# Two-layer graph network: cosine-gated attention, then masked multi-head attention, over graphs

A Trainium2 kernel in Tile, and a series of changes to it. Each change is traced through the code, then its result is given.

`fast_path` handles B graphs as a software pipeline: `period(i)` finishes layer 1 of graph i-1 (`b`), runs layer 0 of graph i (`g`), and projects graph i+1 (`nx`) while graph i+2 (`n2`) is normalised. The tensor engine writes every product into PSUM tiles of one tag, `bank`, with eight slots, and the scalar and vector engines read them out into SBUF tiles with one to six slots per tag. The large projections use seven block products per matrix, written as the generator `seven_products`, whose four steps `period` interleaves with other work. Tile derives the waits from tile accesses and gives a slot at a tile's first write, and the block runs under `tc.manual_schedule()`. Exponentials are taken without a maximum; `chk` collects sums and reciprocals, and `general_path` recomputes everything with a maximum if any is too large.

## The inputs

The reference program's inputs, by name, type and shape:

~~~text
x: float32 [64, 256, 512]
adj: bool [64, 256, 256]
L0_gnn_map_w: float32 [512, 512]
L0_gnn_map_b: float32 [512]
L0_gnn_q_w: float32 [512, 512]
L0_gnn_q_b: float32 [512]
L0_gnn_k_w: float32 [512, 512]
L0_gnn_k_b: float32 [512]
L0_gnn_gcn_map_w: float32 [512, 512]
L0_gnn_gcn_map_b: float32 [512]
L0_gnn_gcn_W: float32 [64, 64]
L1_gnn_Wq: float32 [512, 256]
L1_gnn_Wk: float32 [512, 256]
L1_gnn_Wv: float32 [512, 256]
L1_gnn_Wo: float32 [256, 512]
L1_gnn_bo: float32 [512]
~~~

## The kernel

This version passes the check below.

~~~python
from contextlib import ExitStack
import concourse.bass as bass
import concourse.tile as tile
from concourse import mybir
from concourse.masks import make_identity
from concourse._compat import with_exitstack
F32 = mybir.dt.float32
BF16 = mybir.dt.bfloat16
I32 = mybir.dt.int32
U8 = mybir.dt.uint8
AF = mybir.ActivationFunctionType
ALU = mybir.AluOpType
AX = mybir.AxisListType
BIG = 2.0 ** 100
LN_EPS = 1e-5
COS_EPS = 1e-8
THRESHOLD = 0.1
SUM_MAX = 2.0 ** 60
class Weights:
    BLOCKS = ((0, 0), (1, 0), (1, 1), (0, 1))
    def __init__(self, nc, const, a):
        P, D, DH = 128, a["x"].shape[2], 64
        self.nc, self.const, self.a = nc, const, a
        self.ident = const.tile([P, P], F32, name="ident")
        make_identity(nc, self.ident)
        self.wm, self.bm = self.load_seven("map_wT", "wm"), self.load_b("map_b", "bm")
        self.gt = const.tile([P, P], F32, name="gt")
        nc.vector.memset(self.gt, 0.0)
        for j in range(2):
            nc.scalar.dma_start(out=self.gt[j * DH:(j + 1) * DH, j * DH:(j + 1) * DH], in_=a["gcn_WT"])
        self.gb = const.tile([P, D // P], F32, name="gb")
        nc.scalar.dma_start(out=self.gb, in_=a["gcn_map_b"].rearrange("(c p) -> p c", p=P))
        self.ident_b = const.tile([P, P], BF16, name="ident_b")
        nc.vector.tensor_copy(self.ident_b, self.ident)
        self.ones = const.tile([P, DH], F32, name="ones")
        nc.vector.memset(self.ones, 1.0)
        self.blk32 = const.tile([P, 32], F32, name="blk32")
        nc.vector.memset(self.blk32, 0.0)
        self.sel = const.tile([P, 2, P], F32, name="sel")
        for j in range(2):
            nc.vector.memset(self.blk32[j * DH:(j + 1) * DH, j * 16:(j + 1) * 16], 1.0)
            for k in range(2):
                r = 32 * k + 16 * j
                nc.vector.tensor_add(self.sel[:, k, j * DH:(j + 1) * DH], self.ident[:, r:r + 1].to_broadcast([P, DH]),
                                     self.ident[:, r + DH:r + DH + 1].to_broadcast([P, DH]))
        self.two = const.tile([P, 2, 32], F32, name="two")
        nc.vector.memset(self.two, 0.0)
        for n in range(2):
            nc.vector.memset(self.two[:, n, n:n + 1], 1.0)
        self.wc = const.tile([P, 7, D // P // 2, D // 2], F32, name="wc")
        self.bc = const.tile([P, D], F32, name="bc")
    def load_w(self, key, name):
        ap = self.a[key]
        t = self.const.tile([128, ap.shape[0] // 128, ap.shape[1]], F32, name=name)
        self.nc.gpsimd.dma_start(out=t, in_=ap.rearrange("(c p) f -> p c f", p=128))
        return t
    def load_seven(self, key, name):
        ap = self.a[key]
        half = ap.shape[0] // 2
        t = self.const.tile([128, 7, half // 128, half], F32, name=name)
        for n, (i, j) in enumerate(self.BLOCKS):
            block = ap[i * half:(i + 1) * half, j * half:(j + 1) * half]
            self.nc.gpsimd.dma_start(out=t[:, n], in_=block.rearrange("(c p) f -> p c f", p=128))
        return t
    def finish_seven(self, t):
        sub = self.nc.vector.tensor_sub
        sub(t[:, 5], t[:, 2], t[:, 3])
        sub(t[:, 3], t[:, 3], t[:, 0])
        sub(t[:, 4], t[:, 2], t[:, 3])
        sub(t[:, 6], t[:, 1], t[:, 4])
    def load_b(self, key, name):
        ap = self.a[key]
        t = self.const.tile([128, ap.shape[0] // 128], F32, name=name)
        self.nc.scalar.dma_start(out=t, in_=ap.rearrange("(c p) -> p c", p=128))
        return t
    def load_rest(self):
        self.wq, self.bq = self.load_seven("q_wT", "wq"), self.load_b("q_b", "bq")
        self.wk, self.bk = self.load_seven("k_wT", "wk"), self.load_b("k_b", "bk")
        self.wv1 = self.load_w("Wv", "wv1")
        self.wq1, self.wk1 = self.load_w("Wq", "wq1"), self.load_w("Wk", "wk1")
        self.wo1 = self.load_w("Wo", "wo1")
        bo = self.a["bo"]
        self.bo_b = self.const.tile([128, bo.shape[0]], F32, name="bo_b")
        self.nc.gpsimd.dma_start(out=self.bo_b, in_=bass.AP(tensor=bo.tensor, offset=bo.offset,
                                                            ap=[[0, 128], [1, bo.shape[0]]]))
    def load_folded(self, gws):
        gw = self.a["gcn_map_w"].rearrange("(c p) f -> p c f", p=128)
        for k, t in enumerate(gws):
            self.nc.gpsimd.dma_start(out=t, in_=gw[:, 2 * k:2 * k + 2, :])
    def fold(self, gws, bank, put):
        nc, P = self.nc, 128
        NKC = self.gb.shape[1]
        for c in range(NKC):
            p = bank(f"p_wc{c}", [P, NKC * P])
            for k in range(NKC):
                nc.tensor.matmul(p[:, k * P:(k + 1) * P], gws[k // 2][:, k % 2, c * P:(c + 1) * P], self.gt,
                                 start=True, stop=True)
            put(c, p)
    def fold_bias(self, gbb, bank):
        nc, P = self.nc, 128
        NKC = self.gb.shape[1]
        nc.vector.tensor_copy(gbb, self.gb[:, :, None].to_broadcast([P, NKC, P]))
        p = bank("p_bc", [P, NKC * P])
        for k in range(NKC):
            nc.tensor.matmul(p[:, k * P:(k + 1) * P], gbb[:, k, :], self.gt, start=True, stop=True)
        nc.vector.tensor_copy(self.bc, p)
    def put_seven(self, c, p):
        i, k = divmod(c, self.wc.shape[2])
        half = self.wc.shape[3]
        for j in range(2):
            self.nc.vector.tensor_copy(self.wc[:, self.BLOCKS.index((i, j)), k, :], p[:, j * half:(j + 1) * half])
@with_exitstack
def fast_path(ctx, tc, a, w, chk, out):
    nc = tc.nc
    x, adj = a["x"], a["adj"]
    B, S, D = x.shape
    P, DH = 128, 64
    H0, NKC = D // DH, D // P
    INNER = a["Wq"].shape[1]
    NIC = INNER // P
    NT = S // P
    SCALE = DH ** -0.5
    io = ctx.enter_context(tc.tile_pool(name="io", bufs=4))
    sb2 = ctx.enter_context(tc.tile_pool(name="sb2", bufs=2))
    sb1 = ctx.enter_context(tc.tile_pool(name="sb1", bufs=1))
    small = ctx.enter_context(tc.tile_pool(name="small", bufs=4))
    ring = ctx.enter_context(tc.tile_pool(name="ring", bufs=8, space=bass.MemoryType.PSUM))
    x_t = x.rearrange("b (t p) d -> b p t d", p=P)
    adj_t = adj.rearrange("b (t p) c -> b p t c", p=P)
    out_t = out.rearrange("b (t p) d -> b p t d", p=P)
    def bank(name, shape=(P, 2, S), dtype=F32):
        return ring.tile(list(shape), dtype, tag="bank", name=name)
    class Graph:
        pass
    def load(i):
        g = Graph()
        g.i, g.last, g.e, g.d = i, i == B - 1, {}, {}
        g.xs = io.tile([P, NT, D], F32, tag="xs", name=f"xs{i}")
        nc.sync.dma_start(out=g.xs, in_=x_t[i])
        g.ad = io.tile([P, NT, S], U8, tag="ad", name=f"ad{i}", bufs=3)
        nc.sync.dma_start(out=g.ad, in_=adj_t[i])
        return g
    def moments(g, tag):
        st = small.tile([P, NT, 6], F32, tag="st", name=f"st{tag}")
        g.mv = small.tile([P, NT, 2], F32, tag="mv", name=f"mv{tag}")
        for t in range(NT):
            nc.vector.bn_stats(st[:, t, :], g.xs[:, t, :])
            nc.vector.bn_aggr(g.mv[:, t, :], st[:, t, :])
        g.rs = small.tile([P, NT], F32, tag="rs", name=f"rs{tag}")
        nc.vector.tensor_scalar_add(g.rs, g.mv[:, :, 1], LN_EPS)
    def deviations(g):
        nc.scalar.activation(g.rs, g.rs, AF.Sqrt)
        nc.vector.reciprocal(g.rs, g.rs)
    def normalized(g, tag):
        g.xn = []
        for t in range(NT):
            xn = sb2.tile([P, D], F32, tag="xn", name=f"xn{tag}_{t}")
            nc.vector.tensor_scalar(xn, g.xs[:, t, :], g.mv[:, t, 0:1], g.rs[:, t:t + 1],
                                    op0=ALU.subtract, op1=ALU.mult)
            g.xn.append(xn)
    def turned(g, tag):
        hT = sb1.tile([P, NKC, S], F32, tag="hT", name=f"hT{tag}")
        for t, xn in enumerate(g.xn):
            p = bank(f"p_t{tag}_{t}", [P, NKC, P])
            for c in range(NKC):
                nc.tensor.transpose(p[:, c, :], xn[:, c * P:(c + 1) * P], w.ident)
            nc.scalar.activation(hT[:, :, t * P:(t + 1) * P], p, AF.Relu)
        return hT
    def features_first(wt, src, ms, name):
        p = bank(name)
        nk = wt.shape[1]
        for n, m in enumerate(ms):
            for c in range(nk):
                nc.tensor.matmul(p[:, n, :], wt[:, c, m * P:(m + 1) * P], src[:, c, :],
                                 start=(c == 0), stop=(c == nk - 1))
        return p
    HC = NKC // 2
    def left_factors(src, tag, name):
        a = [src[:, HC * k:HC * (k + 1), t * P:(t + 1) * P] for t in range(2) for k in range(2)]
        ss = sb1.tile([P, 4, HC, P], F32, tag=tag, name=f"{tag}{name}")
        nc.gpsimd.tensor_add(ss[:, 0], a[2], a[3])
        nc.gpsimd.tensor_sub(ss[:, 1], ss[:, 0], a[0])
        nc.gpsimd.tensor_sub(ss[:, 2], a[0], a[2])
        nc.gpsimd.tensor_sub(ss[:, 3], a[1], ss[:, 1])
        return a + [ss[:, k] for k in range(4)]
    def seven_products(left, wt, bias, dst, name, tokens_first=False):
        a11, a12, a21, a22, s1, s2, s3, s4 = left
        opened = set()
        def product(p, region, block, src):
            for c in range(HC):
                if tokens_first:
                    nc.tensor.matmul(region, src[:, c, :], wt[:, block, c, :],
                                     start=p not in opened, stop=True, skip_group_check=True)
                    opened.add(p)
                    continue
                for f in range(HC):
                    nc.tensor.matmul(region[:, f, :], wt[:, block, c, f * P:(f + 1) * P], src[:, c, :],
                                     start=p not in opened, stop=True, skip_group_check=True)
                    opened.add(p)
        shape = [P, HC * P] if tokens_first else [P, HC, P]
        def biased(region, features, what):
            t = sb2.tile(shape, F32, tag=f"u{what}", name=f"u{what}{name}")
            if tokens_first:
                nc.vector.tensor_add(t, region, bias[:, features * HC * P:(features + 1) * HC * P])
                return t
            for f in range(HC):
                m = HC * features + f
                nc.scalar.activation(t[:, f, :], region[:, f, :], AF.Identity, bias=bias[:, m:m + 1])
            return t
        def out(tokens, features, x, y):
            if tokens_first:
                d = dst[:, tokens, HC * P * features:HC * P * (features + 1)]
            else:
                d = dst[:, HC * features:HC * (features + 1), tokens * P:(tokens + 1) * P]
            nc.vector.tensor_add(d, x, y)
        p24 = bank(f"{name}_24", [P, 2] + shape[1:])
        product("24", p24[:, 0], 1, a12)
        product("24", p24[:, 1], 6, a22)
        p2 = biased(p24[:, 0], 0, 2)
        p4 = biased(p24[:, 1], 0, 4)
        yield
        pz = bank(f"{name}_z", shape)
        product("z", pz, 0, a11)
        out(0, 0, pz, p2)
        p53 = bank(f"{name}_53", [P, 2] + shape[1:])
        product("53", p53[:, 0], 3, s1)
        product("53", p53[:, 1], 2, s4)
        p5 = biased(p53[:, 0], 1, 5)
        yield
        product("z", pz, 4, s2)
        u4 = sb2.tile(shape, F32, tag="uu", name=f"uu{name}")
        nc.vector.tensor_add(u4, pz, p5)
        out(0, 1, p53[:, 1], u4)
        yield
        product("z", pz, 5, s3)
        out(1, 1, pz, p5)
        out(1, 0, pz, p4)
        yield
    def edges(g):
        adb = sb1.tile([P, NT, S], BF16, tag="adb", name=f"adb{g.i}")
        nc.gpsimd.tensor_scalar(adb, g.ad, -1.0, 1.0, op0=ALU.mult, op1=ALU.add)
        g.keep = small.tile([P, NT], F32, tag="keep", name=f"keep{g.i}")
        nc.gpsimd.tensor_copy(g.keep, adb[:, :, 0])
        g.mask = sb2.tile([P, NT, S], BF16, tag="mask", name=f"mask{g.i}", bufs=3)
        for t in range(NT):
            nc.sync.dma_start_transpose(out=g.mask[:, :, t * P:(t + 1) * P], in_=adb[:, t, :])
    def mapped(g):
        g.mT = sb1.tile([P, NKC, S], F32, tag="mT", name=f"mT{g.i}")
        return seven_products(g.left_h, w.wm, w.bm, g.mT, f"p_m{g.i}")
    def squares(g):
        g.sq = sb1.tile([P, NKC, S], F32, tag="sq", name=f"sq{g.i}")
        for n in range(2):
            c = slice(2 * n, 2 * n + 2)
            nc.scalar.activation(g.sq[:, c, :], g.mT[:, c, :], AF.Square)
        g.left_m = left_factors(g.mT, "sm", g.i)
    def messages(g):
        g.sem = sb2.tile([P, NT, D], F32, tag="sem", name=f"sem{g.i}")
        return seven_products(g.left_h, w.wc, w.bc, g.sem, f"p_s{g.i}", tokens_first=True)
    def norms(g):
        p = bank(f"p_n{g.i}", [P, S])
        for c in range(NKC):
            nc.tensor.matmul(p[32 * c:32 * (c + 1), :], w.blk32, g.sq[:, c, :], start=True, stop=True)
        return p
    def lengths(g, p):
        g.rn = sb1.tile([P, S], F32, tag="rn", name=f"rn{g.i}")
        nc.vector.tensor_scalar_max(g.rn, p, COS_EPS * COS_EPS)
    def spread(g):
        ps = [bank(f"p_b{g.i}_{h}") for h in range(2)]
        for k in range(2):
            for h in range(2):
                r = slice(h * DH, (h + 1) * DH)
                nc.tensor.matmul(ps[h][:, k, :], w.sel[r, k, :], g.rn[r, :], start=True, stop=True)
        g.nT = sb1.tile([P, NKC, S], F32, tag="nT", name=f"nT{g.i}")
        for h in range(2):
            c = slice(2 * h, 2 * h + 2)
            nc.vector.tensor_mul(g.nT[:, c, :], g.mT[:, c, :], ps[h])
    def queries(g):
        g.qT = sb1.tile([P, NKC, S], F32, tag="qT", name=f"qT{g.i}")
        return seven_products(g.left_m, w.wq, w.bq, g.qT, f"p_q{g.i}")
    def keys(g):
        g.kT = sb1.tile([P, NKC, S], F32, tag="kT", name=f"kT{g.i}")
        return seven_products(g.left_m, w.wk, w.bk, g.kT, f"p_k{g.i}")
    def products(rows, cols, c, name):
        ps = [bank(f"{name}_{s}", [P, NT, S]) for s in range(2)]
        for j in range(NT):
            for s in range(2):
                h = slice(s * DH, (s + 1) * DH)
                nc.tensor.matmul(ps[s][:, j, :], rows[h, c, j * P:(j + 1) * P], cols[h, c, :], start=True, stop=True)
        return ps
    def exps(ps, name):
        e = sb2.tile([P, 2, NT * S], F32, tag="e", name=f"e{name}", bufs=6)
        for s, p in enumerate(ps):
            nc.scalar.activation(e[:, s, :], p.rearrange("p j q -> p (j q)"), AF.Exp, scale=SCALE)
        return e
    def masked(e, mask, edges):
        m = mask.rearrange("p j q -> p (j q)")[:, None, :].to_broadcast([P, 2, NT * S])
        if edges:
            nc.vector.scalar_tensor_tensor(e, m, 0.5, e, op0=ALU.is_lt, op1=ALU.mult)
        else:
            nc.vector.tensor_mul(e, e, m)
    def far(ps, e):
        for s, p in enumerate(ps):
            nc.vector.scalar_tensor_tensor(e[:, s, :], p.rearrange("p j q -> p (j q)"), THRESHOLD, e[:, s, :],
                                           op0=ALU.is_gt, op1=ALU.mult)
    def halves(e, name):
        d = sb2.tile([P, 2, S], F32, tag="d", name=f"d{name}", bufs=6)
        nc.gpsimd.tensor_add(d, e[:, :, :S], e[:, :, S:])
        return d
    def weighed(av, n, vs, q, h0):
        for j in range(NT):
            for s in range(2):
                nc.tensor.matmul(av[s * DH:(s + 1) * DH, n, :], vs[:, j, (h0 + s) * DH:(h0 + s + 1) * DH],
                                 q[:, s, j * S:(j + 1) * S], start=(j == 0), stop=(j == NT - 1))
    def far_off(g, c, co):
        far(co, g.e[c])
        if not g.last:
            for j in range(NT):
                nc.gpsimd.tensor_add(g.d[c], g.d[c], g.e[c][:, :, j * S:(j + 1) * S])
    def values(g, n):
        av = bank(f"av{g.i}_{n}")
        for c in (2 * n, 2 * n + 1):
            weighed(av, c - 2 * n, g.sem, g.e[c], 2 * c)
        nc.scalar.activation(g.avs[:, 2 * n:2 * n + 2, :], av, AF.Relu)
    def sums(g):
        sm = bank(f"sm{g.i}", [P, S])
        for n in range(2):
            for k in range(4):
                c, s = 2 * n + k // 2, k % 2
                parts = [g.d[c][:, s, :]]
                if g.last:
                    parts += [g.e[c][:, s, j * S:(j + 1) * S] for j in range(NT)]
                for m, part in enumerate(parts):
                    nc.tensor.matmul(sm[32 * k:32 * (k + 1), :], w.two[:, n, :], part,
                                     start=(n == 0 and m == 0), stop=(n == 1 and m == len(parts) - 1))
        nc.scalar.activation(g.sms, sm, AF.Copy, accum_out=chk[:, g.i, 0:1])
    def sums_back(g):
        rt = bank(f"rt{g.i}", [P, NT, P])
        for t in range(NT):
            nc.tensor.transpose(rt[:, t, :], g.sms[:, t * P:(t + 1) * P], w.ident)
        r = small.tile([P, NT, 2, 4], F32, tag="r", name=f"r{g.i}")
        nc.vector.reciprocal(r, rt.rearrange("p t (k n) -> p t n k", n=32)[:, :, :2, :])
        rc = small.tile([P, NT, 2, 4], F32, tag="rc", name=f"rc{g.i}")
        nc.scalar.activation(rc, r, AF.Copy, accum_out=chk[:, g.i, 1:2])
        g.rk = small.tile([P, NT, H0], F32, tag="rk", name=f"rk{g.i}")
        for t in range(NT):
            nc.vector.tensor_scalar_mul(g.rk[:, t, :], r[:, t].rearrange("p n k -> p (n k)"), g.keep[:, t:t + 1])
    def heads_back(g):
        for t in range(NT):
            p = bank(f"p_l{g.i}_{t}", [P, NKC, P])
            for c in range(NKC):
                nc.tensor.transpose(p[:, c, :], g.avs[:, c, t * P:(t + 1) * P], w.ident)
            o = sb2.tile([P, H0, DH], F32, tag="xn", name=f"o{g.i}_{t}")
            nc.vector.tensor_mul(o, p.rearrange("p c (h d) -> p (c h) d", d=DH),
                                 g.rk[:, t, :, None].to_broadcast([P, H0, DH]))
            nc.gpsimd.tensor_add(g.xs[:, t, :], g.xs[:, t, :], o.rearrange("p h d -> p (h d)"))
    def values1(b):
        av = bank(f"av1_{b.i}")
        for c in range(NIC):
            weighed(av, c, b.v, b.e1[c], 2 * c)
        b.avs1 = sb1.tile([P, NIC, S], F32, tag="avs1", name=f"avs1_{b.i}")
        nc.scalar.copy(b.avs1, av)
    def sums1(b):
        zb = bank(f"zb{b.i}")
        for c in range(NIC):
            for s in range(2):
                parts = [b.e1[c][:, s, j * S:(j + 1) * S] for j in range(NT)] if b.last else [b.d1[c][:, s, :]]
                for m, part in enumerate(parts):
                    nc.tensor.matmul(zb[s * DH:(s + 1) * DH, c, :], w.ones, part,
                                     start=(m == 0), stop=(m == len(parts) - 1))
        b.z = sb1.tile([P, NIC, S], F32, tag="z", name=f"z{b.i}")
        nc.scalar.activation(b.z, zb, AF.Copy, accum_out=chk[:, b.i, 2:3])
    def divided(b):
        nc.vector.reciprocal(b.z, b.z)
        nc.vector.tensor_mul(b.avs1, b.avs1, b.z)
    def result(b, t):
        p = bank(f"p_o{b.i}_{t}", [P, D])
        for c in range(NIC):
            nc.tensor.matmul(p, b.avs1[:, c, t * P:(t + 1) * P], w.wo1[:, c, :], start=(c == 0), stop=(c == NIC - 1))
        nc.vector.tensor_add(b.xs[:, t, :], p, b.xs[:, t, :])
    def period(i):
        g = graphs.get(i) if i < B else None
        b, nx, n2 = graphs.get(i - 1), graphs.get(i + 1), graphs.get(i + 2)
        def off_edges(cs):
            for c in cs if g else ():
                masked(g.e[c], g.mask, edges=False)
                g.d[c] = halves(g.e[c], f"0_{i}_{c}")
        if nx:
            m, s = mapped(nx), messages(nx)
            next(m)
        if b:
            b.e1 = [exps(products(b.k1T, b.q1T, c, f"sc1_{b.i}_{c}"), f"1_{b.i}_{c}") for c in range(NIC)]
            for c in range(NIC):
                masked(b.e1[c], b.mask, edges=True)
            if not b.last:
                b.d1 = [halves(b.e1[c], f"1_{b.i}_{c}") for c in range(NIC)]
        if g:
            spread(g)
            for c in range(NKC):
                g.e[c] = exps(products(g.kT, g.qT, c, f"sc0_{i}_{c}"), f"0_{i}_{c}")
        off_edges((0, 1))
        if nx:
            next(m)
        off_edges((2,))
        if nx:
            next(m)
        off_edges((3,))
        if nx:
            next(s)
            next(m)
            squares(nx)
        if g:
            for c in range(NKC):
                far_off(g, c, products(g.nT, g.nT, c, f"co{i}_{c}"))
        if nx:
            q = queries(nx)
            for step in (q, q, s, q, s, q, s):
                next(step)
        if n2:
            edges(n2)
            moments(n2, f"0_{n2.i}")
        if b:
            values1(b)
            sums1(b)
            divided(b)
        if g:
            g.avs = sb1.tile([P, NKC, S], F32, tag="wide", name=f"avs{i}")
            g.sms = sb1.tile([P, S], F32, tag="sms", name=f"sms{i}")
            values(g, 0)
            values(g, 1)
            sums(g)
        if nx:
            p_n = norms(nx)
            k = keys(nx)
            next(k)
        if b:
            nc.scalar.activation(b.z, b.z, AF.Copy, accum_out=chk[:, b.i, 3:4])
        if g:
            sums_back(g)
            heads_back(g)
        if nx:
            next(k)
            lengths(nx, p_n)
        if g:
            moments(g, f"1_{i}")
        if nx:
            next(k)
        if g:
            deviations(g)
        if n2:
            deviations(n2)
        if g:
            normalized(g, f"1_{i}")
        if nx:
            nc.scalar.activation(nx.rn, nx.rn, AF.Sqrt)
        nc.scalar.activation(spare[:, 1:], spare[:, :1], AF.Exp)
        if b:
            for t in range(NT):
                result(b, t)
            nc.sync.dma_start(out=out_t[b.i], in_=b.xs)
        if i + 3 < B:
            graphs[i + 3] = load(i + 3)
        if g:
            hT = turned(g, f"1_{i}")
            for t in range(NT):
                nc.gpsimd.tensor_add(g.xs[:, t, :], g.xs[:, t, :], w.bo_b)
        if nx:
            next(k)
            nc.vector.reciprocal(nx.rn, nx.rn)
        if n2:
            normalized(n2, f"0_{n2.i}")
        if g:
            g.v = sb1.tile([P, NT, INNER], F32, tag="v", name=f"v{i}")
            p = bank(f"p_v{i}", [P, NT, INNER])
            for t in range(NT):
                for c in range(NKC):
                    nc.tensor.matmul(p[:, t, :], hT[:, c, t * P:(t + 1) * P], w.wv1[:, c, :],
                                     start=(c == 0), stop=(c == NKC - 1))
            nc.scalar.copy(g.v, p)
            g.q1T = sb1.tile([P, NIC, S], F32, tag="q1T", name=f"q1T{i}")
            g.k1T = sb1.tile([P, NIC, S], F32, tag="k1T", name=f"k1T{i}")
            nc.scalar.copy(g.q1T, features_first(w.wq1, hT, range(NIC), f"p_q1{i}"))
            nc.vector.tensor_copy(g.k1T, features_first(w.wk1, hT, range(NIC), f"p_k1{i}"))
        if n2:
            normal_input(n2)
    def normal_input(g):
        g.hT = turned(g, f"0_{g.i}")
        g.left_h = left_factors(g.hT, "sh", g.i)
    with tc.manual_schedule():
        spare = small.tile([P, 2], F32, tag="spare", name="spare", bufs=1)
        nc.vector.memset(spare, 0.0)
        graphs = {0: load(0)}
        gws = [sb2.tile([P, 2, D], F32, tag="e", name=f"gw{k}", bufs=6) for k in range(2)]
        w.load_folded(gws)
        graphs.update({n: load(n) for n in range(1, min(3, B))})
        w.load_rest()
        def first(n):
            edges(graphs[n])
            moments(graphs[n], f"0_{n}")
            deviations(graphs[n])
            normalized(graphs[n], f"0_{n}")
            normal_input(graphs[n])
        first(0)
        w.finish_seven(w.wm)
        g = graphs[0]
        m = mapped(g)
        next(m)
        next(m)
        next(m)
        w.fold(gws, bank, w.put_seven)
        next(m)
        squares(g)
        w.fold_bias(sb2.tile([P, NKC, P], F32, tag="xn", name="gbb"), bank)
        w.finish_seven(w.wc)
        p_n = norms(g)
        lengths(g, p_n)
        nc.scalar.activation(g.rn, g.rn, AF.Sqrt)
        nc.vector.reciprocal(g.rn, g.rn)
        for t in (w.wq, w.wk):
            w.finish_seven(t)
        q, k, s = queries(g), keys(g), messages(g)
        for step in (s,) * 4 + (q, k) * 4:
            next(step)
        if B > 1:
            first(1)
        for i in range(B + 1):
            period(i)
@with_exitstack
def general_path(ctx, tc, a, w, out):
    nc = tc.nc
    x, adj = a["x"], a["adj"]
    B, S, D = x.shape
    P, DH = 128, 64
    H0, NKC = D // DH, D // P
    INNER = a["Wq"].shape[1]
    H1, NIC = INNER // DH, INNER // P
    NT = S // P
    SCALE = DH ** -0.5
    one = ctx.enter_context(tc.tile_pool(name="gone", bufs=1))
    wq = one.tile([P, NKC, D], F32, tag="gwq", name="gwq")
    nc.sync.dma_start(out=wq, in_=a["q_wT"].rearrange("(c p) f -> p c f", p=P))
    wm = one.tile([P, NKC, D], F32, tag="gwm", name="gwm")
    nc.sync.dma_start(out=wm, in_=a["map_wT"].rearrange("(c p) f -> p c f", p=P))
    wc = one.tile([P, NKC, D], F32, tag="gwc", name="gwc")
    gws = [one.tile([P, 2, D], F32, tag=f"ggw{k}", name=f"ggw{k}") for k in range(2)]
    w.load_folded(gws)
    wk = one.tile([P, NKC, D], F32, tag="gwk", name="gwk")
    nc.sync.dma_start(out=wk, in_=a["k_wT"].rearrange("(c p) f -> p c f", p=P))
    two = ctx.enter_context(tc.tile_pool(name="gtwo", bufs=2))
    small = ctx.enter_context(tc.tile_pool(name="gsmall", bufs=4))
    ps2 = ctx.enter_context(tc.tile_pool(name="gps2", bufs=2, space=bass.MemoryType.PSUM))
    ps1 = ctx.enter_context(tc.tile_pool(name="gps1", bufs=4, space=bass.MemoryType.PSUM))
    blk = one.tile([P, P], F32, tag="gblk", name="gblk")
    nc.vector.memset(blk, 0.0)
    for j in range(P // DH):
        nc.vector.memset(blk[j * DH:(j + 1) * DH, j * DH:(j + 1) * DH], 1.0)
    x_t = x.rearrange("b (t p) d -> p (b t) d", p=P)
    adj_t = adj.rearrange("b (t p) c -> p (b t) c", p=P)
    out_t = out.rearrange("b (t p) d -> p (b t) d", p=P)
    def bank(name, shape):
        return ps1.tile(shape, F32, tag="gbank", name=name)
    def norm_relu_T(xs, tag):
        hT = one.tile([P, NKC, S], F32, tag="ghT", name=f"ghT{tag}")
        for t in range(NT):
            st = small.tile([P, 6], F32, tag="gst", name=f"gst{tag}_{t}")
            mv = small.tile([P, 2], F32, tag="gmv", name=f"gmv{tag}_{t}")
            rs = small.tile([P, 1], F32, tag="grs", name=f"grs{tag}_{t}")
            nc.vector.bn_stats(st, xs[:, t, :])
            nc.vector.bn_aggr(mv, st)
            nc.vector.tensor_scalar_add(rs, mv[:, 1:2], LN_EPS)
            nc.scalar.activation(rs, rs, AF.Sqrt)
            nc.vector.reciprocal(rs, rs)
            xn = two.tile([P, D], F32, tag="gxn", name=f"gxn{tag}_{t}")
            nc.vector.tensor_scalar(xn, xs[:, t, :], mv[:, 0:1], rs, op0=ALU.subtract, op1=ALU.mult)
            p = bank(f"gp_t{tag}_{t}", [P, NKC, P])
            for c in range(NKC):
                nc.tensor.transpose(p[:, c, :], xn[:, c * P:(c + 1) * P], w.ident)
            nc.scalar.activation(hT[:, :, t * P:(t + 1) * P], p, AF.Relu)
        return hT
    def features_first(wt, src, m, name):
        p = bank(name, [P, S])
        nk = wt.shape[1]
        for c in range(nk):
            nc.tensor.matmul(p, wt[:, c, m * P:(m + 1) * P], src[:, c, :], start=(c == 0), stop=(c == nk - 1))
        return p
    def tokens_first(wt, src, t, name):
        nk, width = wt.shape[1], wt.shape[2]
        p = bank(name, [P, width])
        for c in range(nk):
            nc.tensor.matmul(p, src[:, c, t * P:(t + 1) * P], wt[:, c, :], start=(c == 0), stop=(c == nk - 1))
        return p
    def exp_scores(neg, qT, kT, t, c0, name, sums=None):
        sc = ps2.tile([P, 2, 2, S], F32, tag="gsc", name=f"gsc{name}")
        for s in range(2):
            nc.tensor.matmul(sc[:, s], w.ident_b, neg[:, t:t + 1, :].to_broadcast([P, 2, S]),
                             start=True, stop=False)
        for i in range(2):
            for s in range(2):
                nc.tensor.matmul(sc[:, s, i, :], qT[s * DH:(s + 1) * DH, c0 + i, t * P:(t + 1) * P],
                                 kT[s * DH:(s + 1) * DH, c0 + i, :], start=False, stop=(i == 1))
        mx = small.tile([P, 2, 2], F32, tag="gmx", name=f"gmx{name}")
        nc.vector.tensor_reduce(mx, sc, AX.X, ALU.max)
        nc.vector.tensor_scalar_mul(mx, mx, -SCALE)
        e = two.tile([P, 2, 2, S], F32, tag="ge", name=f"ge{name}")
        for s in range(2):
            for i in range(2):
                j = 2 * i + s
                nc.scalar.activation(e[:, s, i, :], sc[:, s, i, :], AF.Exp, bias=mx[:, s, i:i + 1], scale=SCALE,
                                     accum_out=None if sums is None else sums[:, j:j + 1])
        return e
    def mix(e, v, h0, name):
        eT = two.tile([P, 2, 2, NT, P], F32, tag="geT", name=f"geT{name}")
        for s in range(2):
            p = bank(f"gp_eT{name}_{s}", [P, 2, NT, P])
            for i in range(2):
                for k in range(NT):
                    nc.tensor.transpose(p[:, i, k, :], e[:, s, i, k * P:(k + 1) * P], w.ident)
            nc.vector.tensor_copy(eT[:, s], p)
        av = bank(f"gp_av{name}", [P, 4, DH + 1])
        for i in range(2):
            for s in range(2):
                j = 2 * i + s
                for k in range(NT):
                    nc.tensor.matmul(av[:, j, :], eT[:, s, i, k, :], v[:, k, h0 + j, :],
                                     start=(k == 0), stop=(k == NT - 1))
        return av
    w.fold(gws, bank, lambda c, p: nc.vector.tensor_copy(wc[:, c, :], p))
    with tc.For_i(0, B) as b:
        xs = one.tile([P, NT, D], F32, tag="gxs", name="gxs")
        nc.sync.dma_start(out=xs, in_=x_t[:, bass.ds(b * NT, NT), :])
        ad = one.tile([P, NT, S], U8, tag="gad", name="gad")
        nc.sync.dma_start(out=ad, in_=adj_t[:, bass.ds(b * NT, NT), :])
        neg0 = one.tile([P, NT, S], BF16, tag="gneg0", name="gneg0")
        nc.gpsimd.tensor_scalar(neg0, ad, -BIG, 0.0, op0=ALU.mult, op1=ALU.add)
        neg1 = one.tile([P, NT, S], BF16, tag="gneg1", name="gneg1")
        nc.gpsimd.tensor_scalar(neg1, ad, -1.0, BIG, op0=ALU.add, op1=ALU.mult)
        keep = one.tile([P, NT], F32, tag="gkeep", name="gkeep")
        nc.gpsimd.tensor_scalar(keep, ad[:, :, 0], -1.0, 1.0, op0=ALU.mult, op1=ALU.add)
        hT = norm_relu_T(xs, "0")
        mT = one.tile([P, NKC, S], F32, tag="gmT", name="gmT")
        nT = one.tile([P, NKC, S], F32, tag="gnT", name="gnT")
        for m in range(NKC):
            p = features_first(wm, hT, m, f"gp_m{m}")
            nc.vector.tensor_scalar_add(mT[:, m, :], p, w.bm[:, m:m + 1])
        sem = one.tile([P, NT, H0, DH + 1], F32, tag="gsem", name="gsem")
        nc.gpsimd.memset(sem[:, :, :, DH:], 1.0)
        for t in range(NT):
            p = tokens_first(wc, hT, t, f"gp_s{t}")
            nc.vector.tensor_add(sem[:, t, :, :DH], p.rearrange("p (h d) -> p h d", d=DH),
                                 w.bc.rearrange("p (h d) -> p h d", d=DH))
        for m in range(NKC):
            sq = two.tile([P, S], F32, tag="gsq", name=f"gsq{m}")
            nc.gpsimd.tensor_mul(sq, mT[:, m, :], mT[:, m, :])
            p = bank(f"gp_n{m}", [P, S])
            nc.tensor.matmul(p, blk, sq, start=True, stop=True)
            rn = two.tile([P, S], F32, tag="grn", name=f"grn{m}")
            nc.vector.tensor_scalar_max(rn, p, COS_EPS * COS_EPS)
            nc.scalar.activation(rn, rn, AF.Sqrt)
            nc.vector.reciprocal(rn, rn)
            nc.gpsimd.tensor_mul(nT[:, m, :], mT[:, m, :], rn)
        qT = one.tile([P, NKC, S], F32, tag="gqT", name="gqT")
        kT = one.tile([P, NKC, S], F32, tag="gkT", name="gkT")
        for m in range(NKC):
            p = features_first(wq, mT, m, f"gp_q{m}")
            nc.scalar.activation(qT[:, m, :], p, AF.Identity, bias=w.bq[:, m:m + 1])
            p = features_first(wk, mT, m, f"gp_k{m}")
            nc.vector.tensor_scalar_add(kT[:, m, :], p, w.bk[:, m:m + 1])
        for t in range(NT):
            for g in range(H0 // 4):
                name = f"0_{t}_{g}"
                zs = small.tile([P, 4], F32, tag="gzs", name=f"gzs{name}")
                e = exp_scores(neg0, qT, kT, t, 2 * g, name, sums=zs)
                co = ps2.tile([P, 2, 2, S], F32, tag="gsc", name=f"gco{name}")
                for c in range(2):
                    for s in range(2):
                        nc.tensor.matmul(co[:, s, c, :],
                                         nT[s * DH:(s + 1) * DH, 2 * g + c, t * P:(t + 1) * P],
                                         nT[s * DH:(s + 1) * DH, 2 * g + c, :], start=True, stop=True)
                nc.vector.scalar_tensor_tensor(e, co, THRESHOLD, e, op0=ALU.is_gt, op1=ALU.mult)
                av = mix(e, sem, 4 * g, name)
                r = small.tile([P, 4], F32, tag="gr", name=f"gr{name}")
                nc.vector.scalar_tensor_tensor(r, av[:, :, DH], keep[:, t:t + 1], zs, op0=ALU.mult, op1=ALU.add)
                nc.vector.reciprocal(r, r)
                nc.vector.tensor_scalar_mul(r, r, keep[:, t:t + 1])
                o = two.tile([P, 4, DH], F32, tag="go", name=f"go{name}")
                nc.vector.scalar_tensor_tensor(o, av[:, :, :DH], 0.0, r[:, :, None].to_broadcast([P, 4, DH]),
                                               op0=ALU.max, op1=ALU.mult)
                xg = xs[:, t, g * 4 * DH:(g + 1) * 4 * DH]
                nc.gpsimd.tensor_add(xg, xg, o.rearrange("p h d -> p (h d)"))
        hT = norm_relu_T(xs, "1")
        for t in range(NT):
            nc.gpsimd.tensor_add(xs[:, t, :], xs[:, t, :], w.bo_b)
        q1T = one.tile([P, NIC, S], F32, tag="gq1T", name="gq1T")
        k1T = one.tile([P, NIC, S], F32, tag="gk1T", name="gk1T")
        for m in range(NIC):
            nc.scalar.copy(q1T[:, m, :], features_first(w.wq1, hT, m, f"gp_q1{m}"))
            nc.vector.tensor_copy(k1T[:, m, :], features_first(w.wk1, hT, m, f"gp_k1{m}"))
        v = one.tile([P, NT, H1, DH + 1], F32, tag="gv", name="gv")
        nc.gpsimd.memset(v[:, :, :, DH:], 1.0)
        for t in range(NT):
            p = tokens_first(w.wv1, hT, t, f"gp_v{t}")
            nc.scalar.copy(v[:, t, :, :DH], p.rearrange("p (h d) -> p h d", d=DH))
        for t in range(NT):
            name = f"1_{t}"
            e = exp_scores(neg1, q1T, k1T, t, 0, name)
            av = mix(e, v, 0, name)
            r = small.tile([P, 4], F32, tag="gr", name=f"gr{name}")
            nc.vector.reciprocal(r, av[:, :, DH])
            o = two.tile([P, 4, DH], F32, tag="go", name=f"go{name}")
            nc.vector.tensor_mul(o, av[:, :, :DH], r[:, :, None].to_broadcast([P, 4, DH]))
            of = o.rearrange("p h d -> p (h d)")
            p = bank(f"gp_oT{name}", [P, NIC, P])
            for c in range(NIC):
                nc.tensor.transpose(p[:, c, :], of[:, c * P:(c + 1) * P], w.ident)
            oT = two.tile([P, NIC, P], F32, tag="goT", name=f"goT{name}")
            nc.scalar.copy(oT, p)
            p = bank(f"gp_o{name}", [P, D])
            for c in range(NIC):
                nc.tensor.matmul(p, oT[:, c, :], w.wo1[:, c, :], start=(c == 0), stop=(c == NIC - 1))
            y = two.tile([P, D], F32, tag="gy", name=f"gy{name}")
            nc.vector.tensor_add(y, p, xs[:, t, :])
            nc.sync.dma_start(out=out_t[:, bass.ds(b * NT + t, 1), :], in_=y[:, None, :])
@with_exitstack
def two_layer_kernel(
    ctx: ExitStack,
    tc: tile.TileContext,
    x: bass.AP,
    adj: bass.AP,
    map_wT: bass.AP,
    map_b: bass.AP,
    q_wT: bass.AP,
    q_b: bass.AP,
    k_wT: bass.AP,
    k_b: bass.AP,
    gcn_map_w: bass.AP,
    gcn_map_b: bass.AP,
    gcn_WT: bass.AP,
    Wq: bass.AP,
    Wk: bass.AP,
    Wv: bass.AP,
    Wo: bass.AP,
    bo: bass.AP,
    out: bass.AP,
):
    nc = tc.nc
    a = dict(x=x, adj=adj, map_wT=map_wT, map_b=map_b, q_wT=q_wT, q_b=q_b, k_wT=k_wT, k_b=k_b,
             gcn_map_w=gcn_map_w, gcn_map_b=gcn_map_b, gcn_WT=gcn_WT, Wq=Wq, Wk=Wk, Wv=Wv, Wo=Wo, bo=bo)
    P = 128
    const = ctx.enter_context(tc.tile_pool(name="const", bufs=1))
    w = Weights(nc, const, a)
    B = x.shape[0]
    chk = const.tile([P, B, 4], F32, name="chk")
    nc.vector.memset(chk, 0.0)
    fast_path(tc, a, w, chk, out)
    bad = const.tile([1, 1], I32, name="bad")
    with tc.tile_pool(name="fps", bufs=1, space=bass.MemoryType.PSUM) as psum:
        nc.vector.tensor_single_scalar(chk, chk, SUM_MAX, op=ALU.is_le)
        ok = const.tile([P, 1], F32, name="ok")
        nc.vector.tensor_reduce(ok, chk, AX.XY, ALU.min)
        p = psum.tile([1, P], F32, name="p_ok")
        nc.tensor.transpose(p, ok, w.ident)
        low = const.tile([1, 1], F32, name="low")
        nc.vector.tensor_reduce(low, p, AX.X, ALU.min)
        nc.vector.tensor_scalar(bad, low, -1.0, 1.0, op0=ALU.mult, op1=ALU.add)
    with tc.If(nc.values_load(bad[0:1, 0:1]) > 0):
        general_path(tc, a, w, out)
_INS = ["x", "adj", "L0_gnn_map_w", "L0_gnn_map_b", "L0_gnn_q_w", "L0_gnn_q_b", "L0_gnn_k_w", "L0_gnn_k_b",
        "L0_gnn_gcn_map_w", "L0_gnn_gcn_map_b", "L0_gnn_gcn_W", "L1_gnn_Wq", "L1_gnn_Wk", "L1_gnn_Wv",
        "L1_gnn_Wo", "L1_gnn_bo"]
_TRANSPOSED = {"L0_gnn_map_w", "L0_gnn_q_w", "L0_gnn_k_w", "L0_gnn_gcn_W"}
def kernel(**inputs):
    import numpy as _np
    import concourse.bacc as _bacc
    import concourse.tile as _tile
    from concourse import mybir as _mybir
    from concourse.bass_utils import run_bass_kernel_spmd as _run
    nc = _bacc.Bacc("TRN2", target_bir_lowering=False, num_devices=1)
    arrays, args = {}, []
    for name in _INS:
        a = _np.asarray(inputs[name])
        a = _np.ascontiguousarray(a.T if name in _TRANSPOSED else a)
        arrays[f"in_{name}_dram"] = a
        args.append(nc.dram_tensor(f"in_{name}_dram", a.shape, _mybir.dt.from_np(a.dtype), kind="ExternalInput").ap())
    o = nc.dram_tensor("out_0_dram", inputs["x"].shape, _mybir.dt.float32, kind="ExternalOutput").ap()
    with _tile.TileContext(nc) as tc:
        two_layer_kernel(tc, *args, o)
    r = _run(nc, [arrays], core_ids=[0])
    return r.results[0]["out_0_dram"]
~~~

## The check

Each version is built for the chip and then run in the instruction-level simulator with its race detector on. The run must end, and the outputs must be finite and agree with the reference within bounds. A version can fail by a data race (a PSUM bank conflict among them), a semaphore race, a deadlock, NaN or inf, wrong values, a read of memory that it has not written, or a refusal by the build. The simulator fills memory that was never written with NaN and refuses most reads of bytes that still belong to an earlier tile. Tile gives a tile its slot at its first write; tiles of one tag take their slots in the order in which the code first writes them, while other ready work may be reordered; a deadlock over slots is found when the kernel is built.

## Change 1, to the kernel above

~~~diff
--- before.py
+++ after.py
@@ -384,36 +384,42 @@
             for c in cs if g else ():
                 masked(g.e[c], g.mask, edges=False)
                 g.d[c] = halves(g.e[c], f"0_{i}_{c}")
+        if g:
+            spread(g)
+            for c in range(NKC):
+                g.e[c] = exps(products(g.kT, g.qT, c, f"sc0_{i}_{c}"), f"0_{i}_{c}")
+        off_edges(range(NKC - 1))
         if nx:
             m, s = mapped(nx), messages(nx)
             next(m)
-        if b:
-            b.e1 = [exps(products(b.k1T, b.q1T, c, f"sc1_{b.i}_{c}"), f"1_{b.i}_{c}") for c in range(NIC)]
-            for c in range(NIC):
-                masked(b.e1[c], b.mask, edges=True)
-            if not b.last:
-                b.d1 = [halves(b.e1[c], f"1_{b.i}_{c}") for c in range(NIC)]
-        if g:
-            spread(g)
-            for c in range(NKC):
-                g.e[c] = exps(products(g.kT, g.qT, c, f"sc0_{i}_{c}"), f"0_{i}_{c}")
-        off_edges((0, 1))
+            next(m)
+        off_edges([NKC - 1])
         if nx:
             next(m)
-        off_edges((2,))
-        if nx:
-            next(m)
-        off_edges((3,))
-        if nx:
             next(s)
             next(m)
             squares(nx)
-        if g:
-            for c in range(NKC):
-                far_off(g, c, products(g.nT, g.nT, c, f"co{i}_{c}"))
+        co, sc = {}, {}
+        for c in range(NKC):
+            if g:
+                co[c] = products(g.nT, g.nT, c, f"co{i}_{c}")
+            if b and c == 1:
+                sc = [products(b.k1T, b.q1T, k, f"sc1_{b.i}_{k}") for k in range(NIC)]
+            if g and c < 2:
+                far_off(g, c, co[c])
+        if b:
+            b.e1 = [exps(sc[k], f"1_{b.i}_{k}") for k in range(NIC)]
+            for k in range(NIC):
+                masked(b.e1[k], b.mask, edges=True)
+            if not b.last:
+                b.d1 = [halves(b.e1[k], f"1_{b.i}_{k}") for k in range(NIC)]
+        if g:
+            far_off(g, 2, co[2])
+            far_off(g, 3, co[3])
         if nx:
+            next(s)
             q = queries(nx)
-            for step in (q, q, s, q, s, q, s):
+            for step in (q, q, s, q, s, q):
                 next(step)
         if n2:
             edges(n2)
@@ -452,7 +458,7 @@
             normalized(g, f"1_{i}")
         if nx:
             nc.scalar.activation(nx.rn, nx.rn, AF.Sqrt)
-        nc.scalar.activation(spare[:, 1:], spare[:, :1], AF.Exp)
+        nc.scalar.activation(spare, spare, AF.Exp)
         if b:
             for t in range(NT):
                 result(b, t)
@@ -479,7 +485,7 @@
             g.q1T = sb1.tile([P, NIC, S], F32, tag="q1T", name=f"q1T{i}")
             g.k1T = sb1.tile([P, NIC, S], F32, tag="k1T", name=f"k1T{i}")
             nc.scalar.copy(g.q1T, features_first(w.wq1, hT, range(NIC), f"p_q1{i}"))
-            nc.vector.tensor_copy(g.k1T, features_first(w.wk1, hT, range(NIC), f"p_k1{i}"))
+            nc.scalar.copy(g.k1T, features_first(w.wk1, hT, range(NIC), f"p_k1{i}"))
         if n2:
             normal_input(n2)
     def normal_input(g):
~~~

The change reorders `period` so that layer-0 scores and masking come first and layer-1 scores are issued among the `co` products, moves the `k1T` copy to the scalar engine, and makes the `spare` activation in place. Two things are to be checked: whether the eight `bank` slots suffice with `co[1]` and `sc` open together, and whether `spare` stays finite through every `period` call.

`products` opens two tiles of tag `bank` per call. When the `co` loop begins, `m` has run four steps and `s` one, whose only tile, `p24`, is read out inside the step, so no bank is open in code order. `co[0]` takes two and `far_off` reads them. `co[1]` and the four tiles of `sc` make six; `far_off` closes two, and `co[2]` and `co[3]` raise four to eight. The next bank lines are readers, `exps(sc[k], ...)`, so eight slots suffice.

`nc.vector.memset(spare, 0.0)` runs once, before the loop. Each `period` then runs `nc.scalar.activation(spare, spare, AF.Exp)`, so one call's output is the next call's input: 0 becomes 1, then 2.72, 15.2 and 3.8 million. The fifth call overflows FP32 and writes infinity to both columns. `for i in range(B + 1)` reaches it with four graphs, the size from which `if i + 3 < B:` loads anything. Nothing else reads `spare`, so `out` on a chip would be unharmed; the simulator refuses the infinity.

Verdict: it produces NaN or inf.

Result: the version produced NaN or inf.

~~~text
NonfiniteError: dt.float32@spare_114_set:[[2, 128], [1, 2]]_acted has 256 nonfinite elements, 100%
~~~

## Change 2, to the kernel above

~~~diff
--- before.py
+++ after.py
@@ -384,36 +384,42 @@
             for c in cs if g else ():
                 masked(g.e[c], g.mask, edges=False)
                 g.d[c] = halves(g.e[c], f"0_{i}_{c}")
+        if g:
+            spread(g)
+            for c in range(NKC):
+                g.e[c] = exps(products(g.kT, g.qT, c, f"sc0_{i}_{c}"), f"0_{i}_{c}")
+        off_edges(range(NKC - 1))
         if nx:
             m, s = mapped(nx), messages(nx)
             next(m)
-        if b:
-            b.e1 = [exps(products(b.k1T, b.q1T, c, f"sc1_{b.i}_{c}"), f"1_{b.i}_{c}") for c in range(NIC)]
-            for c in range(NIC):
-                masked(b.e1[c], b.mask, edges=True)
-            if not b.last:
-                b.d1 = [halves(b.e1[c], f"1_{b.i}_{c}") for c in range(NIC)]
-        if g:
-            spread(g)
-            for c in range(NKC):
-                g.e[c] = exps(products(g.kT, g.qT, c, f"sc0_{i}_{c}"), f"0_{i}_{c}")
-        off_edges((0, 1))
+            next(m)
+        off_edges([NKC - 1])
         if nx:
             next(m)
-        off_edges((2,))
-        if nx:
-            next(m)
-        off_edges((3,))
-        if nx:
             next(s)
             next(m)
             squares(nx)
-        if g:
-            for c in range(NKC):
-                far_off(g, c, products(g.nT, g.nT, c, f"co{i}_{c}"))
+        co, sc = {}, {}
+        for c in range(NKC):
+            if g:
+                co[c] = products(g.nT, g.nT, c, f"co{i}_{c}")
+            if b and c == 1:
+                sc = [products(b.k1T, b.q1T, k, f"sc1_{b.i}_{k}") for k in range(NIC)]
+            if g and c < 2:
+                far_off(g, c, co[c])
+        if b:
+            b.e1 = [exps(sc[k], f"1_{b.i}_{k}") for k in range(NIC)]
+            for k in range(NIC):
+                masked(b.e1[k], b.mask, edges=True)
+            if not b.last:
+                b.d1 = [halves(b.e1[k], f"1_{b.i}_{k}") for k in range(NIC)]
+        if g:
+            far_off(g, 2, co[2])
+            far_off(g, 3, co[3])
         if nx:
+            next(s)
             q = queries(nx)
-            for step in (q, q, s, q, s, q, s):
+            for step in (q, q, s, q, s, q):
                 next(step)
         if n2:
             edges(n2)
@@ -452,7 +458,7 @@
             normalized(g, f"1_{i}")
         if nx:
             nc.scalar.activation(nx.rn, nx.rn, AF.Sqrt)
-        nc.scalar.activation(spare[:, 1:], spare[:, :1], AF.Exp)
+        nc.scalar.activation(spare, spare, AF.Exp)
         if b:
             for t in range(NT):
                 result(b, t)
@@ -479,14 +485,14 @@
             g.q1T = sb1.tile([P, NIC, S], F32, tag="q1T", name=f"q1T{i}")
             g.k1T = sb1.tile([P, NIC, S], F32, tag="k1T", name=f"k1T{i}")
             nc.scalar.copy(g.q1T, features_first(w.wq1, hT, range(NIC), f"p_q1{i}"))
-            nc.vector.tensor_copy(g.k1T, features_first(w.wk1, hT, range(NIC), f"p_k1{i}"))
+            nc.scalar.copy(g.k1T, features_first(w.wk1, hT, range(NIC), f"p_k1{i}"))
         if n2:
             normal_input(n2)
     def normal_input(g):
         g.hT = turned(g, f"0_{g.i}")
         g.left_h = left_factors(g.hT, "sh", g.i)
     with tc.manual_schedule():
-        spare = small.tile([P, 2], F32, tag="spare", name="spare", bufs=1)
+        spare = small.tile([P, 1], F32, tag="spare", name="spare", bufs=1)
         nc.vector.memset(spare, 0.0)
         graphs = {0: load(0)}
         gws = [sb2.tile([P, 2, D], F32, tag="e", name=f"gw{k}", bufs=6) for k in range(2)]
~~~

The change reorders `period` so that layer-1 scores are issued among the `co` products, copies `k1T` on the scalar engine, and shrinks `spare` to one column that `AF.Exp` reads and overwrites. Two things are to be checked: whether the values in `spare` stay finite over all `period` calls, and whether each `co` and `sc` tile gets a `bank` slot without a circular wait.

`spare` is now one column, `[P, 1]`, set to zero by `nc.vector.memset(spare, 0.0)` before the loop and by no line afterwards. `nc.scalar.activation(spare, spare, AF.Exp)` runs once in every `period`, and its input is what the previous call left. The column goes 0, 1, 2.72, 15.2, 3.8 million over four calls. The fifth call needs the exponential of 3.8 million, while FP32 overflows for arguments above about 88, so every partition receives infinity. `for i in range(B + 1)` makes five calls with four graphs, the size from which `if i + 3 < B:` loads a graph at all. The column feeds nothing but itself, so a chip would still deliver its `out`; the simulator rejects the infinite result.

The ring itself is sufficient. With `m` finished and `s` between steps, no bank is open before the `co` loop. `co[1]` with `sc` makes 2 + 4 = 6, `far_off` returns two, and `co[2]` and `co[3]` reach eight before `exps(sc[k], ...)` reads four out.

Verdict: it produces NaN or inf.

Result: the version produced NaN or inf.

~~~text
NonfiniteError: dt.float32@spare_114_set:[[1, 128], [1, 1]]_acted has 128 nonfinite elements, 100%
~~~

## Change 3, to the kernel above

~~~diff
--- before.py
+++ after.py
@@ -384,36 +384,42 @@
             for c in cs if g else ():
                 masked(g.e[c], g.mask, edges=False)
                 g.d[c] = halves(g.e[c], f"0_{i}_{c}")
+        if g:
+            spread(g)
+            for c in range(NKC):
+                g.e[c] = exps(products(g.kT, g.qT, c, f"sc0_{i}_{c}"), f"0_{i}_{c}")
+        off_edges(range(NKC - 1))
         if nx:
             m, s = mapped(nx), messages(nx)
             next(m)
-        if b:
-            b.e1 = [exps(products(b.k1T, b.q1T, c, f"sc1_{b.i}_{c}"), f"1_{b.i}_{c}") for c in range(NIC)]
-            for c in range(NIC):
-                masked(b.e1[c], b.mask, edges=True)
-            if not b.last:
-                b.d1 = [halves(b.e1[c], f"1_{b.i}_{c}") for c in range(NIC)]
-        if g:
-            spread(g)
-            for c in range(NKC):
-                g.e[c] = exps(products(g.kT, g.qT, c, f"sc0_{i}_{c}"), f"0_{i}_{c}")
-        off_edges((0, 1))
+            next(m)
+        off_edges([NKC - 1])
         if nx:
             next(m)
-        off_edges((2,))
-        if nx:
-            next(m)
-        off_edges((3,))
-        if nx:
             next(s)
             next(m)
             squares(nx)
-        if g:
-            for c in range(NKC):
-                far_off(g, c, products(g.nT, g.nT, c, f"co{i}_{c}"))
+        co, sc = {}, {}
+        for c in range(NKC):
+            if g:
+                co[c] = products(g.nT, g.nT, c, f"co{i}_{c}")
+            if b and c == 1:
+                sc = [products(b.k1T, b.q1T, k, f"sc1_{b.i}_{k}") for k in range(NIC)]
+            if g and c < 2:
+                far_off(g, c, co[c])
+        if b:
+            b.e1 = [exps(sc[k], f"1_{b.i}_{k}") for k in range(NIC)]
+            for k in range(NIC):
+                masked(b.e1[k], b.mask, edges=True)
+            if not b.last:
+                b.d1 = [halves(b.e1[k], f"1_{b.i}_{k}") for k in range(NIC)]
+        if g:
+            far_off(g, 2, co[2])
+            far_off(g, 3, co[3])
         if nx:
+            next(s)
             q = queries(nx)
-            for step in (q, q, s, q, s, q, s):
+            for step in (q, q, s, q, s, q):
                 next(step)
         if n2:
             edges(n2)
@@ -479,7 +485,7 @@
             g.q1T = sb1.tile([P, NIC, S], F32, tag="q1T", name=f"q1T{i}")
             g.k1T = sb1.tile([P, NIC, S], F32, tag="k1T", name=f"k1T{i}")
             nc.scalar.copy(g.q1T, features_first(w.wq1, hT, range(NIC), f"p_q1{i}"))
-            nc.vector.tensor_copy(g.k1T, features_first(w.wk1, hT, range(NIC), f"p_k1{i}"))
+            nc.scalar.copy(g.k1T, features_first(w.wk1, hT, range(NIC), f"p_k1{i}"))
         if n2:
             normal_input(n2)
     def normal_input(g):
~~~

The change moves layer-0 scores and masking to the front of `period`, issues layer-1 scores among the `co` products, shifts one `messages` step earlier, and copies `k1T` on the scalar engine. Two things are to be checked: whether every `co` and `sc` tile gets a `bank` slot without a circular wait, and whether the six `e` slots serve `g.e` and then `b.e1`.

Every `products` call opens two `bank` tiles. At the `co` loop, `m` has taken its four steps and `s` its first, whose `p24` is read by both `biased` calls, so none is open in code order. `co[0]` opens two and `far_off` closes them. `co[1]` makes two and `sc`, with `NIC` = 2, six; `far_off` returns two; `co[2]` and `co[3]` make eight. No further bank is written before `exps(sc[k], ...)` and the last two `far_off` calls empty all eight. Each new tile's slot therefore waits only for readers that stand earlier in the code, and no circle forms.

`exps` takes an `e` slot per call: four for `g.e`, then two for `b.e1`, six of six. Their last readers are `values1(b)`, `sums1(b)`, `values(g, 0)`, `values(g, 1)` and `sums(g)`, all later in the same `period` and before the next one's first `exps`. The two `gws` tiles also hold `e` slots, but `w.fold` reads them in the prologue, before `period(0)`. The six slots serve both groups.

Verdict: it passes the check.

Result: the version passed the check.

## Change 4, to the kernel above

~~~diff
--- before.py
+++ after.py
@@ -81,12 +81,12 @@
         self.wo1 = self.load_w("Wo", "wo1")
         bo = self.a["bo"]
         self.bo_b = self.const.tile([128, bo.shape[0]], F32, name="bo_b")
-        self.nc.gpsimd.dma_start(out=self.bo_b, in_=bass.AP(tensor=bo.tensor, offset=bo.offset,
+        self.nc.sync.dma_start(out=self.bo_b, in_=bass.AP(tensor=bo.tensor, offset=bo.offset,
                                                             ap=[[0, 128], [1, bo.shape[0]]]))
     def load_folded(self, gws):
         gw = self.a["gcn_map_w"].rearrange("(c p) f -> p c f", p=128)
         for k, t in enumerate(gws):
-            self.nc.gpsimd.dma_start(out=t, in_=gw[:, 2 * k:2 * k + 2, :])
+            self.nc.sync.dma_start(out=t, in_=gw[:, 2 * k:2 * k + 2, :])
     def fold(self, gws, bank, put):
         nc, P = self.nc, 128
         NKC = self.gb.shape[1]
~~~

The change issues the DMAs that load `bo_b` and the `gws` tiles from the sync queue instead of the gpsimd queue, those of `gws` in both paths. Two things are to be checked: whether the `bo_b` and `gws` transfers need only what a sync-issued DMA can do, and whether the matmuls in `fold` wait for the `gws` data to land.

`load_folded` fills `[P, 2, D]` F32 tiles and the other line fills `bo_b`, `[128, 512]` F32. Their sibling parameters `gcn_map_b` and `gcn_WT` already reach F32 tiles through `nc.scalar`, so these are taken as plain 4-byte copies. The Trainium skill's DMA page reserves cast, accumulate and indirect transfers for gpsimd; none occurs here. Step `[0, 128]` in `bo_b` repeats only the source, which is allowed. With 128 partitions outermost, 16 engines share 256 rows per `gws` tile or 128 for `bo_b`, 16 or 8 each, far below 65,535. Both transfers suit the sync queue.

In `fold`, `gws[k // 2][:, k % 2, c * P:(c + 1) * P]` is a matmul operand, so Tile orders the matmul after the DMA that wrote that tile, on the DMA's full completion count, whichever queue issued it. The same tracking orders `nc.gpsimd.tensor_add(g.xs[:, t, :], g.xs[:, t, :], w.bo_b)`. In `fast_path` the `gws` tiles are the first two of tag `e`, which has six slots, and in `general_path` each has a tag of its own, so their issue on sync waits for no earlier tile of the tag. The matmuls read landed data.

Verdict: it passes the check.

Result: the version passed the check.

## Change 5, to the kernel above

~~~diff
--- before.py
+++ after.py
@@ -353,6 +353,14 @@
             nc.vector.tensor_mul(o, p.rearrange("p c (h d) -> p (c h) d", d=DH),
                                  g.rk[:, t, :, None].to_broadcast([P, H0, DH]))
             nc.gpsimd.tensor_add(g.xs[:, t, :], g.xs[:, t, :], o.rearrange("p h d -> p (h d)"))
+    def values_in(g):
+        g.v = sb1.tile([P, NT, INNER], F32, tag="v", name=f"v{g.i}")
+        p = bank(f"p_v{g.i}", [P, NT, INNER])
+        for t in range(NT):
+            for c in range(NKC):
+                nc.tensor.matmul(p[:, t, :], g.h1T[:, c, t * P:(t + 1) * P], w.wv1[:, c, :],
+                                 start=(c == 0), stop=(c == NKC - 1))
+        nc.vector.tensor_copy(g.v, p)
     def values1(b):
         av = bank(f"av1_{b.i}")
         for c in range(NIC):
@@ -362,16 +370,17 @@
     def sums1(b):
         zb = bank(f"zb{b.i}")
         for c in range(NIC):
-            for s in range(2):
-                parts = [b.e1[c][:, s, j * S:(j + 1) * S] for j in range(NT)] if b.last else [b.d1[c][:, s, :]]
-                for m, part in enumerate(parts):
-                    nc.tensor.matmul(zb[s * DH:(s + 1) * DH, c, :], w.ones, part,
-                                     start=(m == 0), stop=(m == len(parts) - 1))
+            last = NT - 1 if b.last else 0
+            for m in range(last + 1):
+                for s in range(2):
+                    part = b.e1[c][:, s, m * S:(m + 1) * S] if b.last else b.d1[c][:, s, :]
+                    nc.tensor.matmul(zb[s * DH:(s + 1) * DH, c, :], w.ones, part, start=(m == 0), stop=(m == last))
         b.z = sb1.tile([P, NIC, S], F32, tag="z", name=f"z{b.i}")
         nc.scalar.activation(b.z, zb, AF.Copy, accum_out=chk[:, b.i, 2:3])
     def divided(b):
-        nc.vector.reciprocal(b.z, b.z)
-        nc.vector.tensor_mul(b.avs1, b.avs1, b.z)
+        for q in (slice(0, P), slice(P, S)) if b.last else (slice(0, S),):
+            nc.vector.reciprocal(b.z[:, :, q], b.z[:, :, q])
+            nc.vector.tensor_mul(b.avs1[:, :, q], b.avs1[:, :, q], b.z[:, :, q])
     def result(b, t):
         p = bank(f"p_o{b.i}_{t}", [P, D])
         for c in range(NIC):
~~~

The change defines a helper `values_in`, interleaves the two partition halves in the accumulation loop of `sums1`, and splits `divided` into two column ranges for the last graph. Two things are to be checked: whether the two groups open together in `zb` keep their partial sums across each other's `start`, and whether the slices in `divided` cover each column of `b.z` and `b.avs1` exactly once.

`zb` is `[P, 2, S]` F32 with S = 256, one 2 KiB bank. With `b.last`, `m` runs over 0 and 1, and for each `m` the halves `zb[0:64]` and `zb[64:128]` are written in turn, so two groups are open together. The half at 64 issues `start` while the half at 0 still lacks its second part. On the Trainium skill's PSUM page, a group's first matmul clears written bits only in the 32-partition quadrants that it writes: quadrants 2 and 3 here, against 0 and 1. Each half's second matmul finds its own bits set and adds. The `start` for c = 1 comes after both groups of c = 0 have ended, and it clears bits, not data. For other graphs `last` is 0 and each group is one matmul. The sums hold.

`divided` uses 0 to 128 and 128 to 256 for the last graph, and 0 to 256 otherwise. Each column of `b.z` is inverted once and then multiplies the same column of `b.avs1` once. `values_in` is defined but never called.

Verdict: it passes the check.

Result: the version passed the check.

## Change 6, on top of change 3

~~~diff
--- before.py
+++ after.py
@@ -524,7 +524,7 @@
         for t in (w.wq, w.wk):
             w.finish_seven(t)
         q, k, s = queries(g), keys(g), messages(g)
-        for step in (s,) * 4 + (q, k) * 4:
+        for step in (s, q, k) * 4:
             next(step)
         if B > 1:
             first(1)
~~~

The change steps the prologue's `messages`, `queries` and `keys` generators in rotation, where `messages` formerly ran to its end before the other two alternated. Two things are to be checked: whether the `bank` ring holds every PSUM tile the three generators keep open together, and whether the two slots of each `sb2` tag that `seven_products` writes, such as `u4`, suffice for the tiles live at once.

Step one of each generator writes a `p24`, and the `biased` calls read it out. Step two opens `pz` and `p53`, six tiles for `s`, `q` and `k`. Even with the `p24` of `k` still unread, seven banks are held of eight, so the ring does not block.

Step one also writes `p4`, tag `u4`, whose reader `out(1, 0, pz, p4)` stands in step four. The rotation runs three first steps before any fourth, so `s` and `q` hold both `u4` slots when the scalar activation for `p4` of `k` asks for a third. The block runs under `tc.manual_schedule()`, read here as keeping the code's order on each engine, and the Trainium skill's PSUM page calls the scalar and vector queues strict FIFO. Behind that activation on scalar waits `p5` of `q`. Step three of `q` needs it on vector for `nc.vector.tensor_add(u4, pz, p5)`. Step four of `s`, whose vector add would free a `u4` slot, stands behind that. The circle is closed. Tag `u5` is also one slot short, but its third tile comes later on the scalar queue.

Verdict: it deadlocks.

Result: the version deadlocked.

~~~text
DeadlockException: Deadlock detected!
Tile u4p_k0_350 (needed by I-351, InstActivation from kernel.py::208) is waiting for a slot of tag 'u4' of pool 'sb2' (bufs=2); all of that tag's slots are held by u4p_q0_335, u4p_s0_321.
If the tiles on a line above must be live at the same time, raise bufs= for their tag or give some of them another tag.
  line 790, in kernel: with _tile.TileContext(nc) as tc:
~~~
